# A change to a kernel

A Trainium2 kernel in raw Bass. Each change is traced through the code before it is run; then its result is given, and at the end why.

## The inputs

From the reference program:

~~~python
kernel_name = 'mk_adaln_ffn_d2_seqx_r4_a1afc7'
~~~

The reference program's inputs, by name, type and shape:

~~~text
x: float32 [32, 64, 1024]
cond_128: float32 [32, 128]
fside_S_0: float32 [64]
L0_cond_weight: float32 [64, 16, 9]
L0_cond_c_weight: float32 [64, 128]
L0_ffn_weight: float32 [1024, 1024]
L0_ffn_bias: float32 [1024]
L0_ffn_lora_A: float32 [3, 16, 1024]
L0_ffn_lora_B: float32 [3, 1024, 16]
L0_ffn_lora_start_indices: int32 [4]
L1_cond_W0: float32 [128, 128]
L1_cond_b0: float32 [128]
L1_cond_W1: float32 [128, 128]
L1_cond_b1: float32 [128]
L1_cond_W2: float32 [128, 8]
L1_cond_b2: float32 [8]
L1_cond_weight: float32 [8, 64, 64, 1]
L1_cond_bias_k: float32 [8, 64]
L1_ffn_A: float32 [64, 16, 1024]
L1_ffn_B: float32 [64, 1024, 16]
L1_ffn_Wr: float32 [64, 1024]
~~~

## The kernel

This version passes the check below. Parts that the changes do not touch are left out, as marked.

~~~python
from contextlib import ExitStack
import concourse.bass as bass
from concourse import mybir
F32 = mybir.dt.float32
F32R = mybir.dt.float32r
I32 = mybir.dt.int32
ALU = mybir.AluOpType
ACT = mybir.ActivationFunctionType
AX_X = mybir.AxisListType.X
P = 128
NB, C, L = 32, 64, 1024
GROUPS = 4
GB = NB // GROUPS
NT = GB * C // P
TOK = NT * P
CG, CI, TAPS = 4, 16, 9
PH = 8
Q = L // PH
NCH = L // P
HALF = 512
KR_E, RANK, TOPK = 64, 16, 16
LORA = 3 * 16
FIRST = (("ident", 128), ("cond", 32), ("c_weight", 64), ("fside", 1), ("frow", 64), ("b0", 1), ("b1", 1), ("w2", 8), ("b2", 8))
LATER = (("mix_b", 64), ("batch_row", 32), ("adapter", 1), ("one", 1), ("mix_w", 512))
LORA_LO = 64
LORA_M = LORA_LO + LORA
KC = 8
PIECES = 24
SLOTS = 4
RAWS = 2
ITEMS = 24
QUARTER = TOK // 2
STEPS = 36
RAW = {0: 0, 1: 1, 2: 2, 3: 3, 8: 6, 9: 7, **{n: n - 6 for n in range(14, 22)}, 22: 16, 23: 17, 24: 18, 25: 19,
       32: 22, 33: 23}
RAWS_G = len(RAW)
KEPT = {4: 0, 5: 1, 6: 4, 7: 5, 10: 2, 11: 3, 12: 6, 13: 7,
        26: 14, 27: 15, 28: 8, 29: 9, 30: 12, 31: 13, 34: 10, 35: 11}
RAW_AT = {n: r for r, n in enumerate([*RAW, STEPS, STEPS + 1, STEPS + 2, STEPS + 3])}
S1, S2, S3, S4 = 0, 1, 2, 3
CHUNKS = (4, 5, 6, 7, 0, 1, 2, 3)
LAG = 3
WARM_UP = 12
GATES = 4
NEG = -3.0e38
def adaln_ffn_kernel(nc, conv_x, x, taps, pieces, first_consts, hidden_w, later_consts, lora_a, lora_b,
                     starts, wr, expand, spread, out):
    with ExitStack() as ctx:
        def sb(name, shape, dt=F32):
            return ctx.enter_context(nc.sbuf_tensor(name, shape, dt))
        def sem(name):
            return ctx.enter_context(nc.semaphore(name))
        raw = sb("raw", [P, RAWS, L])
        piece_hi = sb("piece_hi", [P, SLOTS, L], F32R)
        piece_lo = sb("piece_lo", [P, SLOTS, L], F32R)
        x1 = sb("x1", [P, NT, L])
        conv_in = sb("conv_in", [P, GB, CG, Q + 1])
        u_hi = sb("u_hi", [P, NCH, TOK], F32R)
        u_lo = sb("u_lo", [P, NCH, TOK], F32R)
        v_hi = sb("v_hi", [P, NCH, TOK], F32R)
        v_lo = sb("v_lo", [P, NCH, TOK], F32R)
        work = sb("work", [P, NCH, TOK])
        partial = sb("partial", [P, 2, HALF])
        toep = sb("toep", [P, CG, 2, P])
        ones = sb("ones", [P, P])
        cond_bc = sb("cond_bc", [P, GB, C])
        mixb_bc = sb("mixb_bc", [P, GB, C])
        agg = sb("agg", [P, NT, C])
        agg_part = sb("agg_part", [P, NT, C])
        blockdiag = sb("blockdiag", [P, NT, P])
        lora_a_r = sb("lora_a_r", [P, PH, LORA_M], F32R)
        lora_m1 = sb("lora_m1", [P, L], F32R)
        lora_m2 = sb("lora_m2", [P, L], F32R)
# ... lines 74 to 79 left out
        left = sb("left", [P, 2, NT, KR_E])
# ... lines 81 to 95 left out
        def columns(tile, names, name):
            at = 0
            for n, w in names:
                if n == name:
                    return tile[:, at:at + w]
                at += w
# ... lines 102 to 115 left out
        banks = [ctx.enter_context(nc.psum_tensor(f"bank{i}", [P, HALF], F32)) for i in range(8)]
        s_first = sem("s_first")
        s_hidden_w = sem("s_hidden_w")
        s_taps = [sem(f"s_taps{cg}") for cg in range(CG)]
# ... lines 120 to 156 left out
        s_stored = [sem(f"s_stored{i}") for i in range(4)]
        s_f = sem("s_f")
        s_o = sem("s_o")
        s_cond_bc = sem("s_cond_bc")
        s_piece_hi = sem("s_piece_hi")
        s_piece_lo = sem("s_piece_lo")
        s_piece_used = sem("s_piece_used")
        s_convin = [sem(f"s_convin{t}") for t in range(NT)]
        s_conv = sem("s_conv")
        s_lora_h = sem("s_lora_h")
        s_lora_masked = sem("s_lora_masked")
        s_lora_s = sem("s_lora_s")
        s_lora_lo = sem("s_lora_lo")
        s_ffn = sem("s_ffn")
        s_fin = sem("s_fin")
        s_bd = sem("s_bd")
        s_mix = sem("s_mix")
        s_item = sem("s_item")
        s_hi = sem("s_hi")
# ... lines 176 to 189 left out
        gates = nc.dram_tensor("gates", (KR_E, TOK), F32, kind="Internal").ap()
        kept = nc.dram_tensor("kept", (16, 2, P, L), F32, kind="Internal").ap()
        def raw_landed(eng, g, r):
            eng.wait_ge(s_raw[r % RAWS], g * (16 * 10) + 16 * (r // RAWS - 1))
        def step_used(eng, g, n):
            if n < 14:
                eng.wait_ge(s_win, g * 42 + (3 * (n // 2) + (1, 3)[n % 2] - 42))
            elif n < 22:
                eng.wait_ge(s_h, g * NCH + n - 13)
            else:
                eng.wait_ge(s_win, g * 42 + (3 * (n // 2 - 4) + (1, 3)[n % 2] - 42))
        def piece_used(eng, n):
            if 8 <= n < 16:
                eng.wait_ge(s_h, n - 7)
            elif n in (19, 23):
                eng.wait_ge(s_fin, n - 15)
            else:
                eng.wait_ge(s_piece_used, (n if n < 8 else n - 8 - (n > 19)) + 1)
        def won(eng, g, stage, prod, s):
            eng.wait_ge(s_win, g * 42 + (21 * stage + 3 * prod + 2 + s - 42))
        def u_conv(u, b):
            return u[:, :, b * C:(b + 1) * C].rearrange("p j (g o) -> p g j o", g=CG)
        def quarter(th, kh):
            return work[:, 4 * kh:4 * kh + 4, th * QUARTER:(th + 1) * QUARTER]
        def sum_part(part, i):
            return part[:, 2 * i:2 * i + 2, :].rearrange("p a (b c) -> p (a b) c", c=QUARTER)
        def weights(tile, i):
            return tile[:, 2 * i:2 * i + 2, :].rearrange("p a n -> p (a n)")
        def raw_first(n):
            return partial[:, :, :].rearrange("p s n -> p (s n)") if n % 3 == 2 else raw[:, n % 3, :]
        def raw_weights(unit, i):
            if unit == 0:
                return weights(work, i)
            return conv_in[:, :, :, :].rearrange("p b g q -> p (b g q)")[:, i * L:(i + 1) * L]
        def kept_hi(unit, i):
            return weights((v_hi, u_hi, v_hi, u_hi)[unit], i)
        def kept_lo(unit, i):
            return weights((v_lo, u_lo, v_lo, u_lo)[unit], i)
        def load_taps(eng, cg):
            tap, ci = CI, taps.shape[2] * CI
            windows = bass.AP(taps.tensor, taps.offset + cg * CI * ci, [[tap, PH], [ci, CI], [1, 2 * P]])
            eng.dma_start(toep[:, cg].rearrange("r h n -> r (h n)"), windows).then_inc(s_taps[cg], 16)
        def settled(eng):
            eng.sem_inc(s_settled, 1)
        CONV0, MIX0, H0 = 0, 8, 16
        CONV_BANKS = (2, 3, 6, 7, 2, 3, 6, 7)
        FIRST_H_BANKS = (0, 1, 2, 3, 5, 7, 4, 6)
        H_BANKS = (2, 3, 6, 7, 4, 5, 2, 3)
        block = ctx.enter_context(nc.Block())
        @block.sync
        def _(sp):
            def load_raw(r, piece):
                sp.dma_start(raw[:, r % RAWS, :], pieces[piece]).then_inc(s_raw[r % RAWS], 16)
            def load_conv_in(g, t):
                sp.dma_start(conv_in[:, 2 * t:2 * t + 2].rearrange("p b g q -> p (b g q)"),
                             conv_x[bass.ds(g, 1), t].rearrange("a p n -> (a p) n")).then_inc(s_convin[t], 16)
            def load_x(g, th, h):
                cols = slice(h * HALF, (h + 1) * HALF)
                sp.dma_start(x1[:, 2 * th:2 * th + 2, cols],
                             x[g:g + 1, 2 * th:2 * th + 2, :, cols].rearrange("a t p n -> p (a t) n")
                             ).then_inc(s_x[2 * th + h], 16)
            def next_x(g, th, h):
                sp.wait_ge(s_stored[2 * th + h], g * 32 + 32)
                load_x(g + 1, th, h)
            def store(g, t, h, read):
                sp.wait_ge(s_o, g * 22 + read)
                cols = slice(h * HALF, (h + 1) * HALF)
                sp.dma_start(out[bass.ds(g, 1), t, :, cols].rearrange("a p n -> (a p) n"),
                             x1[:, t, cols]).then_inc(s_stored[2 * (t // 2) + h], 16)
            def fetch(g, n):
                step_used(sp, g, n - SLOTS)
                sp.dma_start(piece_hi[:, n % SLOTS, :].bitcast(F32), kept[KEPT[n], 0]).then_inc(s_fetched[n % SLOTS], 16)
                sp.dma_start(piece_lo[:, n % SLOTS, :].bitcast(F32), kept[KEPT[n], 1]).then_inc(s_fetched[n % SLOTS], 16)
            def lo_done(r_lo):
                sp.wait_ge(s_piece_lo, r_lo)
            def cond_bias(g):
                sp.wait_ge(s_item, g * ITEMS + CONV0 + GB)
                sp.dma_start(cond_bc[:, :, :].rearrange("p b c -> p (b c)"),
                             spread[0:1, bass.ds((g + 1) * GB * C, GB * C)].to_broadcast([P, GB * C])
                             ).then_inc(s_cond_bc, 16)
            def mix_bias(g):
                sp.wait_ge(s_item, g * ITEMS + MIX0 + NCH)
                sp.dma_start(mixb_bc[:, :, :].rearrange("p b c -> p (b c)"),
                             spread[1:2, bass.ds((g + 1) * GB * C, GB * C)].to_broadcast([P, GB * C])
                             ).then_inc(s_mixb_bc, 16)
            def first_raw(n):
                sp.dma_start(raw_first(n), pieces[n]).then_inc(s_raw[n % 3], 16)
            def load_weights(unit, i):
                piece = (0, 0, 16, 16)[unit] + (0, 4, 2, 6)[i] + unit % 2
                sp.dma_start(raw_weights(unit, i), pieces[piece]).then_inc(s_comb_in[i], 16)
            def keep_weights(unit, step):
                i = (0, 1, 3, 2)[step]
                at = (0, 0, 8, 8)[unit] + 2 * step + unit % 2
                sp.wait_ge(s_comb_lo, 4 * unit + step + 1)
                sp.dma_start(kept[at, 0], kept_hi(unit, i).bitcast(F32)).then_inc(s_comb[i], 16)
                sp.dma_start(kept[at, 1], kept_lo(unit, i).bitcast(F32)).then_inc(s_comb[i], 16)
            load_conv_in(0, 0)
            load_taps(sp, 1)
# ... lines 288 to 300 left out
            def first_group():
                def next_raw(n):
                    lo_done(n - 2 + (n >= 26))
                    if n < PIECES:
                        first_raw(n)
                    else:
                        load_raw(n, n - PIECES)
                next_raw(3)
                next_raw(4)
                sp.wait_ge(s_lo, CONV0 + GB)
                for i in range(4):
                    load_weights(0, i)
# ... lines 313 to 374 left out
                def next_raw(n):
                    r = RAW_AT[n]
                    lo_done(g * RAWS_G + (3 + r))
                    load_raw(r, RAW[n % STEPS])
# ... lines 379 to 454 left out
        def _(pool):
# ... lines 456 to 461 left out
            def adapters():
                step = 0
                def then(ins, wait=True):
                    nonlocal step
                    ins.then_inc(s_adapter, 1)
                    step += 1
                    if wait:
                        pool.wait_ge(s_adapter, step)
# ... lines 470 to 497 left out
            def onto_diagonal():
                for b in range(2):
                    rows = slice(b * C, (b + 1) * C)
                    pool.tensor_copy(blockdiag[rows, :, rows], agg[rows, :, :]).then_inc(s_bd, 1)
            adapters()
            pool.wait_ge(s_att, 4)
# ... lines 504 to 507 left out
            for g in range(GROUPS):
                pool.wait_ge(s_conv, g * GB + 1)
                onto_diagonal()
                if g < GROUPS - 1:
# ... lines 512 to 519 left out
            def split_raw(g, n):
                r = RAW_AT[n]
                raw_landed(act, g, r)
                act.activation(piece_hi[:, n % SLOTS, :], raw[:, r % RAWS, :], ACT.Copy).then_inc(s_piece_hi, 1)
            def split_hi(g, item, to, of):
                act.wait_ge(s_item, g * ITEMS + item + 1)
                act.activation(to, of, ACT.Copy).then_inc(s_hi, 1)
            def conv_hi(g, b):
                split_hi(g, CONV0 + b, u_conv(u_hi, b), u_conv(work, b))
            def sums_hi(g, at):
                for i, done in ((S1, 1), (S2, 3), (S4, 4), (S3, 4)):
                    act.wait_ge(s_sum, g * 8 - 8 + at + done)
                    of = (quarter(1, 1), quarter(0, 0), quarter(1, 0), quarter(0, 1))[i]
                    act.activation(sum_part(v_hi, i), of, ACT.Copy).then_inc(s_sum_hi, 1)
            def first_product(g, stage, to):
                if stage:
                    act.wait_ge(s_f, g * 24 + 24)
                else:
                    act.wait_ge(s_o, g * 22)
                for s in range(2):
                    won(act, g, stage, 0, s)
                    act.activation(partial[:, s, :], banks[to[s]][:, :], ACT.Copy).then_inc(s_partial, 1)
            def lora_parts(g):
                act.wait_ge(s_lora_masked, g + 1)
                act.activation(lora_s1[0:LORA_M, :], lora_h[0:LORA_M, :], ACT.Identity,
                               bias=ecol[0:LORA_M, 0:1]).then_inc(s_lora_s, 1)
                act.activation(lora_s2[LORA_LO:LORA_M, :], lora_h[0:LORA, :], ACT.Copy).then_inc(s_lora_s, 1)
            def score_out(g, bank):
                act.wait_ge(s_score, g + 1)
                act.activation(score_t[:, :], banks[bank][:, :], ACT.Copy).then_inc(s_score_t, 1)
            def gates_exp(g):
                act.wait_ge(s_topk, 7 * g + 3)
                for t in range(NT):
                    act.activation(expd[:, t, :], left[:, 1, t, :], ACT.Exp,
                                   bias=stat[:, 0, t:t + 1]).then_inc(s_exp, 1)
            def gates_out(g, bank):
                act.wait_ge(s_gate_t, g + 1)
                act.activation(gate_t, banks[bank][0:KR_E, :], ACT.Copy).then_inc(s_gate_hi, 1)
                act.wait_ge(s_gate_hi, g + 1)
                act.dma_start(gates, gate_t).then_inc(s_gates_out, 16)
            def spread_gates(c):
                rows = gates[c * 8:(c + 1) * 8, None, :].to_broadcast([8, RANK, TOK])
                act.dma_start(gate_x[:, c % GATES, :], rows).then_inc(s_gate_x[c % GATES], 16)
            def gated_hi(g, c):
                split_hi(g, H0 + c, u_hi[:, c, :], work[:, c, :])
                if c + GATES < NCH:
                    spread_gates(c + GATES)
            def combined_hi(unit, step):
                i = (0, 1, 3, 2)[step]
                act.wait_ge(s_comb_sum, 4 * unit + step + 1)
                act.activation(kept_hi(unit, i), raw_weights(unit, i), ACT.Copy).then_inc(s_comb_hi, 1)
            def first_group():
                def hidden(n):
                    act.wait_ge(s_p_hid, n + 1)
                    if n == 0:
                        act.wait_ge(s_first, 16)
                    act.activation(hid[:, n, :], banks[0][:, 0:NB], ACT.Gelu, bias=(b0s, b1s)[n]).then_inc(s_hid, 1)
                def spread_first():
                    act.wait_ge(s_p_ctx_bc, 1)
                    act.activation(cond_bc[:, :, :].rearrange("p b c -> p (b c)"), banks[1][:, :],
                                   ACT.Copy).then_inc(s_ctx_bc, 1)
                def biases_out(n, ready, step, done):
                    act.wait_ge(ready, step)
                    act.dma_start(spread[n:n + 1, :].rearrange("a (b c) -> (a b) c", c=C), biases[:, n, :]).then_inc(done, 16)
                def mix_bias():
                    act.wait_ge(s_out_mixb, 16)
                    act.dma_start(mixb_bc[:, :, :].rearrange("p b c -> p (b c)"),
                                  spread[1:2, 0:GB * C].to_broadcast([P, GB * C])).then_inc(s_mixb_bc, 16)
                def logits_exp():
                    act.wait_ge(s_att, 1)
                    act.activation(att[:, 0, :], banks[2][0:NB, 0:KC], ACT.Exp, bias=attstat[:, 0:1],
                                   accum_out=attstat[:, 1:2]).then_inc(s_att_exp, 1)
                def const_hi(n):
                    if n != 2:
                        act.wait_ge((s_lora_a, s_lora_b, None, s_wr)[n], 16)
                    if n == 0:
                        act.wait_ge(s_ones, 4)
                    to, of = ((lora_a_r[:, :, 0:LORA], lora_a_raw), (lora_m1[:, :], lora_b_stage),
                              (lora_m2[0:LORA_LO, :], x1[0:LORA_LO, 1, :]), (wr_r[:, :, 0:KR_E], wr_raw))[n]
                    act.activation(to, of, ACT.Copy).then_inc(s_const_hi, 1)
                def split_first(n):
                    act.wait_ge(s_raw[n % 3], 16 * (n // 3 + 1))
                    if n >= SLOTS:
                        piece_used(act, n - SLOTS)
                    act.activation(piece_hi[:, n % SLOTS, :], raw_first(n), ACT.Copy).then_inc(s_piece_hi, 1)
# ... lines 605 to 675 left out
                def next_split(n):
                    step_used(act, g, n - SLOTS)
                    split_raw(g, n)
# ... lines 679 to 729 left out
        def _(dve):
            dve.wait_ge(s_ones, 4)
            def split_raw(g, n):
                r = RAW_AT[n]
                dve.wait_ge(s_piece_hi, g * RAWS_G + (5 + r))
                dve.tensor_tensor(piece_lo[:, n % SLOTS, :], raw[:, r % RAWS, :],
                                  piece_hi[:, n % SLOTS, :].bitcast(F32), ALU.subtract).then_inc(s_piece_lo, 1)
            def split_lo(g, item, to, of, hi):
                dve.wait_ge(s_hi, g * ITEMS + item + 1)
                dve.tensor_tensor(to, of, hi, ALU.subtract).then_inc(s_lo, 1)
            def conv_item(b, bank):
                bias = cond_bc[:, b:b + 1, :].rearrange("p a (g o) -> p (a g) o", g=CG)
                dve.tensor_tensor(u_conv(work, b),
                                  banks[bank][:, :].rearrange("p (g j o) -> p g j o", g=CG, j=PH),
                                  bias[:, :, None, :].to_broadcast([P, CG, PH, CI]), ALU.add).then_inc(s_item, 1)
            def conv_lo(g, b):
                split_lo(g, CONV0 + b, u_conv(u_lo, b), u_conv(work, b), u_conv(u_hi, b).bitcast(F32))
            def masked(g, bank):
                dve.wait_ge(s_lora_h, g + 1)
                mask = lora_mask[0:LORA_M, bass.ds(g * GB, GB)]
                dve.tensor_tensor(lora_h[0:LORA_M, :].rearrange("p (b c) -> p b c", b=GB),
                                  banks[bank][0:LORA_M, :].rearrange("p (b c) -> p b c", b=GB),
                                  mask[:, :, None].to_broadcast([LORA_M, GB, C]), ALU.mult).then_inc(s_lora_masked, 1)
            def lora_rest(g):
                dve.wait_ge(s_lora_s, 2 * g + 1)
                dve.wait_ge(s_lora_masked, g + 1)
                dve.tensor_tensor(lora_s2[0:LORA, :], lora_h[0:LORA, :], lora_s1[0:LORA, :].bitcast(F32),
                                  ALU.subtract).then_inc(s_lora_lo, 1)
            def add(of, t, h, done):
                half = x1[:, t, h * HALF:(h + 1) * HALF]
                dve.tensor_tensor(half, half, of, ALU.add).then_inc(done, 1)
            def add_partial(bank, s, done):
                dve.tensor_tensor(partial[:, s, :], partial[:, s, :], banks[bank][:, :], ALU.add).then_inc(done, 1)
            def mix_item(g, i, c, bank):
                dve.wait_ge(s_mix, g * NCH + i + 1)
                dve.tensor_tensor(work[:, c, :], banks[bank][:, :], mixb_bc[:, :, :].rearrange("p b c -> p (b c)"),
                                  ALU.add).then_inc(s_item, 1)
            def mix_lo(g, i, c):
                split_lo(g, MIX0 + i, v_lo[:, c, :], work[:, c, :], v_hi[:, c, :].bitcast(F32))
# ... lines 769 to 810 left out
            def gated(g, c, bank):
                dve.wait_ge(s_h, g * NCH + c + 1)
                dve.wait_ge(s_gate_x[c % GATES], g * (16 * NCH // GATES) + 16 * (c // GATES + 1))
                dve.tensor_tensor(work[:, c, :], banks[bank][:, :], gate_x[:, c % GATES, :], ALU.mult).then_inc(s_item, 1)
            def gated_lo(g, c):
                split_lo(g, H0 + c, u_lo[:, c, :], work[:, c, :], u_hi[:, c, :].bitcast(F32))
# ... lines 817 to 829 left out
            def combined_lo(unit, step):
                i = (0, 1, 3, 2)[step]
                dve.wait_ge(s_comb_hi, 4 * unit + step + 1)
                dve.tensor_tensor(kept_lo(unit, i), raw_weights(unit, i), kept_hi(unit, i).bitcast(F32),
                                  ALU.subtract).then_inc(s_comb_lo, 1)
            def first_group():
                def context():
                    dve.wait_ge(s_first, 16)
                    dve.wait_ge(s_p_ctx, 1)
                    dve.tensor_scalar(ctx_t[0:C, :], banks[3][0:C, 0:GB], fs[0:C], None, ALU.add).then_inc(s_ctx, 1)
                    dve.wait_ge(s_ctx, 1)
                    dve.tensor_tensor(diag, ident[0:C, None, 0:C].to_broadcast([C, GB, C]),
                                      ctx_t[0:C, :, None].to_broadcast([C, GB, C]), ALU.mult).then_inc(s_ctx, 1)
                def rest_of_context():
                    dve.wait_ge(s_p_ctx, 2)
                    dve.tensor_copy(biases[:, 0, :], banks[2][0:NB, 0:C]).then_inc(s_ctx, 1)
                def softmax_max():
                    dve.wait_ge(s_p_logit, 1)
                    dve.tensor_reduce(attstat[:, 0:1], banks[2][0:NB, 0:KC], AX_X, ALU.max, negate=True).then_inc(s_att, 1)
                def softmax():
                    dve.wait_ge(s_att_exp, 1)
                    dve.reciprocal(attstat[:, 2:3], attstat[:, 1:2]).then_inc(s_att, 1)
                    dve.wait_ge(s_att, 2)
                    dve.tensor_scalar(att[:, 1, :], att[:, 0, :], attstat[:, 2:3], None, ALU.mult).then_inc(s_att, 1)
                    dve.wait_ge(s_att, 3)
                    dve.tensor_tensor(att_diag[0:NB], ident[0:NB, 0:NB, None].to_broadcast([NB, NB, KC]),
                                      att[:, 1, None, :].to_broadcast([NB, NB, KC]), ALU.mult).then_inc(s_mixb, 1)
                def mix_weights():
                    dve.wait_ge(s_p_att, 1)
                    dve.tensor_copy(att_t[0:KC, :], banks[6][0:KC, 0:NB]).then_inc(s_mixb, 1)
                    dve.wait_ge(s_p_att, 2)
                    both = banks[5][:, 0:NB * KC].rearrange("p (t b k) -> p t b k", b=2, k=KC)
                    dve.tensor_copy(att_pair[0:C], both[0:C, :, 0, :])
                    dve.tensor_copy(att_pair[C:P], both[C:P, :, 1, :]).then_inc(s_att, 1)
                def mix_bias():
                    dve.wait_ge(s_p_att, 3)
                    dve.tensor_copy(biases[:, 1, :], banks[4][0:NB, 0:C]).then_inc(s_mixb, 1)
                def const_lo(n):
                    dve.wait_ge(s_const_hi, (1, 2, 4)[n])
                    to, of, hi = ((lora_a_r[:, :, LORA_LO:LORA_M], lora_a_raw, lora_a_r[:, :, 0:LORA]),
                                  (lora_m2[LORA_LO:P, :], x1[LORA_LO:P, 1, :], lora_m1[LORA_LO:P, :]),
                                  (wr_r[:, :, KR_E:P], wr_raw, wr_r[:, :, 0:KR_E]))[n]
                    dve.tensor_tensor(to, of, hi.bitcast(F32), ALU.subtract).then_inc(s_const_lo, 1)
                def split_first(n):
                    dve.wait_ge(s_piece_hi, n + 1)
                    dve.tensor_tensor(piece_lo[:, n % SLOTS, :], raw_first(n),
                                      piece_hi[:, n % SLOTS, :].bitcast(F32), ALU.subtract).then_inc(s_piece_lo, 1)
                for b in range(GB):
                    if b == 0:
                        context()
                    dve.wait_ge(s_conv, b + 1)
                    if b == 0:
                        dve.wait_ge(s_ctx_bc, 1)
# ... lines 883 to 978 left out
            def group(g, last):
                def sums(at):
                    step = g * 8 - 8 + at
                    dve.tensor_tensor(quarter(1, 1), quarter(1, 0), quarter(1, 1), ALU.add).then_inc(s_sum, 1)
                    dve.tensor_tensor(quarter(1, 0), quarter(0, 0), quarter(1, 0), ALU.subtract).then_inc(s_sum, 1)
                    dve.wait_ge(s_sum, step + 2)
                    dve.tensor_tensor(quarter(0, 0), quarter(1, 1), quarter(0, 0), ALU.subtract).then_inc(s_sum, 1)
                    dve.wait_ge(s_sum, step + 3)
                    dve.tensor_tensor(quarter(0, 1), quarter(0, 1), quarter(0, 0), ALU.subtract).then_inc(s_sum, 1)
                def sum_lo(at, i):
                    done = (1, 2, 4, 3)[i]
                    dve.wait_ge(s_sum_hi, g * 8 - 8 + at + done)
                    of = (quarter(1, 1), quarter(0, 0), quarter(1, 0), quarter(0, 1))[i]
                    dve.tensor_tensor(sum_part(v_lo, i), of, sum_part(v_hi, i).bitcast(F32),
                                      ALU.subtract).then_inc(s_sum_lo, 1)
                def first_product(stage, s):
                    dve.wait_ge(s_partial, g * 4 + (2 * stage + s - 3))
                def read(done, step):
                    dve.wait_ge(done, g * (24 if done is s_f else 22) + step)
                def ffn_done(step):
                    dve.wait_ge(s_ffn, g * 8 + step)
                def x_loaded(th, h):
                    dve.wait_ge(s_x[2 * th + h], g * 16 + 16)
                dve.wait_ge(s_cond_bc, g * 16)
                dve.wait_ge(s_lo, g * ITEMS)
                if g > 1:
                    dve.wait_ge(s_sum_lo, g * 8 - 8)
                for b in range(GB):
                    dve.wait_ge(s_conv, g * GB + b + 1)
                    conv_item(b, CONV_BANKS[b])
                    if b:
                        conv_lo(g, b - 1)
                    if b == 1:
                        split_raw(g, 3)
                conv_lo(g, GB - 1)
                dve.wait_ge(s_lo, g * ITEMS + CONV0 + GB)
                sums(0)
                x_loaded(0, 0)
# ... lines 1017 to 1077 left out
                for n in range(17, 22):
                    split_raw(g, n)
                dve.wait_ge(s_lo, g * ITEMS + H0)
                for c in range(0, 6, 2):
                    gated(g, c, H_BANKS[c])
# ... lines 1083 to 1096 left out
                split_raw(g, 25)
                dve.wait_ge(s_lo, g * ITEMS + ITEMS)
                sums(4)
                for s in range(2):
# ... lines 1101 to 1154 left out
        def _(pe):
            pe.wait_ge(s_ones, 1)
            for _ in range(WARM_UP):
                pe.matmul(banks[7][:, 0:P], ones[:, :], ones[:, :], start=True, stop=True)
            def product(to, left_hi, left_lo, right_hi, right_lo, first, last):
                pe.matmul(to, left_hi, right_hi, start=first, stop=False)
                pe.matmul(to, left_hi, right_lo, start=False, stop=False)
                return pe.matmul(to, left_lo, right_hi, start=False, stop=last)
            def split_done(g, item):
                pe.wait_ge(s_lo, g * ITEMS + item + 1)
            def columns_piece(n, c):
                return (piece_hi[:, n % SLOTS, c * HALF:(c + 1) * HALF], piece_lo[:, n % SLOTS, c * HALF:(c + 1) * HALF])
            def conv(b, bank, cg):
                for h in range(2):
                    mm = pe.matmul(banks[bank][:, cg * P:(cg + 1) * P], conv_in[:, b, cg, h:h + Q],
                                   toep[:, cg, 1 - h, :], start=(h == 0), stop=(h == 1))
                return mm
            def lora_first(g, bank):
                for k in range(NCH):
                    for part in (u_hi, u_lo):
                        mm = pe.matmul(banks[bank][0:LORA_M, :], lora_a_r[:, k, :], part[:, k, :],
                                       start=(k == 0 and part is u_hi), stop=(k == NCH - 1 and part is u_lo))
                mm.then_inc(s_lora_h, 1)
            def lora_second(h, t, bank, start):
                pe.matmul(banks[bank][:, :], lora_s1[0:LORA_M, t * P:(t + 1) * P],
                          lora_m1[0:LORA_M, h * HALF:(h + 1) * HALF], start=start, stop=False)
                pe.matmul(banks[bank][:, :], lora_s2[0:LORA_M + 1, t * P:(t + 1) * P],
                          lora_m2[0:LORA_M + 1, h * HALF:(h + 1) * HALF], start=False,
                          stop=True).then_inc(s_ffn, 1)
            def mix(c, bank):
                for t in range(NT):
                    mm = pe.matmul(banks[bank][:, t * P:(t + 1) * P], x1[:, t, c * P:(c + 1) * P],
                                   blockdiag[:, t, :], start=True, stop=True)
                mm.then_inc(s_mix, 1)
            def score(g, i, c, bank):
                split_done(g, MIX0 + i)
                pe.matmul(banks[bank][:, :], wr_r[:, c, :], v_hi[:, c, :], start=(i == 0), stop=False)
                mm = pe.matmul(banks[bank][:, :], wr_r[:, c, :], v_lo[:, c, :], start=False, stop=(i == NCH - 1))
                if i == NCH - 1:
                    mm.then_inc(s_score, 1)
            def h_part(c, n, bank, ks, order):
                for k in ks:
                    cols = slice(k * P, (k + 1) * P)
                    mm = product(banks[bank][:, :], piece_hi[:, n % SLOTS, cols], piece_lo[:, n % SLOTS, cols],
                                 v_hi[:, k, :], v_lo[:, k, :], k == order[0], k == order[-1])
                if ks[-1] == order[-1]:
                    mm.then_inc(s_h, 1)
            def score_transposed(g, bank):
                pe.wait_ge(s_score_t, g + 1)
                for t in range(NT):
                    mm = pe.transpose(banks[bank][:, t * P:(t + 1) * P], score_t[:, t * P:(t + 1) * P], ident)
                mm.then_inc(s_score_n, 1)
            def gate_transposed(g, bank):
                for t in range(NT):
                    pe.wait_ge(s_gate, g * NT + t + 1)
                    settled(pe)
                    mm = pe.transpose(banks[bank][0:KR_E, t * P:(t + 1) * P], gate[:, t, :], ident)
                mm.then_inc(s_gate_t, 1)
            def first_group():
                def context():
                    pe.wait_ge(s_first, 16)
                    pe.matmul(banks[3][0:C, 0:GB], cw_t, cond_t[:, 0:GB], start=True, stop=True).then_inc(s_p_ctx, 1)
                def hidden(n):
                    if n == 0:
                        pe.wait_ge(s_hidden_w, 16)
                    if n:
                        pe.wait_ge(s_hid, 1)
                    pe.matmul(banks[0][:, 0:NB], (w0s, w1s)[n], (cond_t, hid[:, 0, :])[n], start=True,
                              stop=True).then_inc(s_p_hid, 1)
                def rest_of_context():
                    pe.matmul(banks[2][0:NB, 0:C], cond_t, cw_t, start=True, stop=False)
                    pe.matmul(banks[2][0:NB, 0:C], ones[0:1, 0:NB], frow[0:1, :], start=False,
                              stop=True).then_inc(s_p_ctx, 1)
                def logits():
                    pe.wait_ge(s_hid, 2)
                    pe.wait_ge(s_ctx, 3)
                    pe.matmul(banks[2][0:NB, 0:KC], hid[:, 1, :], w2s, start=True, stop=False)
                    pe.matmul(banks[2][0:NB, 0:KC], ones[0:1, 0:NB], b2s[0:1, :], start=False,
                              stop=True).then_inc(s_p_logit, 1)
                def mix_weights():
                    pe.wait_ge(s_mixb, 1)
                    pe.wait_ge(s_item, CONV0 + 7)
                    pe.transpose(banks[6][0:KC, 0:NB], att[:, 1, :], ident[0:NB, 0:NB]).then_inc(s_p_att, 1)
                    pe.matmul(banks[5][:, 0:NB * KC], ones[0:NB, :], att_diag[0:NB].rearrange("p b k -> p (b k)"),
                              start=True, stop=True).then_inc(s_p_att, 1)
                def mix_bias():
                    pe.wait_ge(s_mixb, 2)
                    pe.wait_ge(s_later, 16)
                    pe.wait_ge(s_item, CONV0 + 5)
                    pe.matmul(banks[4][0:NB, 0:C], att_t[0:KC, :], mixb[0:KC, :], start=True, stop=True).then_inc(s_p_att, 1)
                def piece_ready(n):
                    pe.wait_ge(s_piece_lo, n + 1)
                def ffn_piece(n):
                    h, j = n // 4, n % 4
                    piece_ready(n)
                    for t in range(NT):
                        if n == 0:
                            split_done(0, CONV0 + 2 * t + 1)
                        for c in range(2):
                            k = 2 * j + c
                            mm = product(banks[4 * h + t][:, :], u_hi[:, k, t * P:(t + 1) * P],
                                         u_lo[:, k, t * P:(t + 1) * P], *columns_piece(n, c), k == 0, False)
                        if t == NT - 1:
                            mm.then_inc(s_piece_used, 1)
                        if j == 3:
                            if t == 0:
                                pe.wait_ge(s_lora_s, 2)
                                pe.wait_ge(s_lora_lo, 1)
                                if h == 0:
                                    pe.wait_ge(s_const_hi, 3)
                                    pe.wait_ge(s_const_lo, 2)
                            lora_second(h, t, 4 * h + t, False)
                order = tuple(range(NCH))
                def h_of(c, ks):
                    if ks[0] == 0:
                        piece_ready(8 + c)
                        if c == 7:
                            pe.wait_ge(s_gate_hi, 1)
                    h_part(c, 8 + c, FIRST_H_BANKS[c], ks, order)
                for b in range(GB):
                    if b % 2 == 0:
                        pe.wait_ge(s_convin[b // 2], 16)
                    if b >= 4:
                        pe.wait_ge(s_item, CONV0 + b - 3)
                    for cg in range(CG):
                        if b == 0:
                            pe.wait_ge(s_taps[cg], 16)
                        mm = conv(b, 4 + b % 4, cg)
                    mm.then_inc(s_conv, 1)
                    if b == 0:
                        context()
                        hidden(0)
                    if b == 1:
                        pe.wait_ge(s_ctx, 2)
                        pe.matmul(banks[1][:, :], ones[0:C, :], diag.rearrange("p b c -> p (b c)"), start=True,
                                  stop=True).then_inc(s_p_ctx_bc, 1)
                        rest_of_context()
                    if b == 2:
# ... lines 1293 to 1309 left out
                for i in range(NCH + LAG):
                    if i < NCH:
# ... lines 1312 to 1316 left out
                        if i >= 3:
                            pe.wait_ge(s_item, MIX0 + i - 2)
                        mix(i, 1 + i % 3)
                    if i >= LAG:
# ... lines 1321 to 1332 left out
                for n in range(16, PIECES):
                    h, j = (n - 16) // 4, n % 4
                    piece_ready(n)
                    if n == 16:
                        pe.wait_ge(s_item, H0 + 4)
                    if h == 0:
                        split_done(0, H0 + 2 * j + 1)
                    for t in range(NT):
# ... lines 1341 to 1344 left out
                        if j < 3 and t == NT - 1:
                            mm.then_inc(s_piece_used, 1)
                        if j == 3:
                            mm.then_inc(s_fin, 1)
            def group(g):
                def raw_ready(n):
                    pe.wait_ge(s_piece_lo, g * RAWS_G + (5 + RAW_AT[n]))
                def fetched(n):
                    mine = [m for m in KEPT if m % SLOTS == n % SLOTS]
                    pe.wait_ge(s_fetched[n % SLOTS], g * (32 * len(mine)) + 32 * (mine.index(n) + 1 - len(mine)))
                def block_of(th, kh):
                    return lambda part, k, s: part[:, 4 * kh + k, (2 * th + s) * P:(2 * th + s + 1) * P]
                def sum_of(i):
                    return lambda part, k, s: part[:, 2 * i + k // 2, (2 * (k % 2) + s) * P:(2 * (k % 2) + s + 1) * P]
                def winograd(n, to, hi, lo, rows, stop):
                    for j in range(2):
                        if n + j in RAW:
                            raw_ready(n + j)
                        else:
                            fetched(n + j)
                        for s in range(2):
                            for c in range(2):
                                k = 2 * j + c
                                mm = product(banks[to[s]][:, :], rows(hi, k, s), rows(lo, k, s),
                                             *columns_piece(n + j, c), k == 0, stop and k == 3)
                            if j or s:
                                mm.then_inc(s_win, 1)
                def sum_ready(step):
                    pe.wait_ge(s_sum_lo, g * 8 + (step - 8))
                for b in range(GB):
                    if b % 2 == 0:
                        pe.wait_ge(s_convin[b // 2], g * 16 + 16)
                    if b == 0:
                        pe.wait_ge(s_o, g * 22 - 12)
                    if b == 2:
                        pe.wait_ge(s_o, g * 22 - 8)
                    if b >= 4:
                        pe.wait_ge(s_item, g * ITEMS + CONV0 + b - 3)
                    for cg in range(CG):
                        mm = conv(b, CONV_BANKS[b], cg)
                    mm.then_inc(s_conv, 1)
                split_done(g, CONV0 + 3)
                pe.wait_ge(s_o, g * 22 - 6)
                winograd(0, (4, 5), u_hi, u_lo, block_of(0, 0), True)
                pe.wait_ge(s_item, g * ITEMS + CONV0 + 8)
                winograd(2, (6, 7), u_hi, u_lo, block_of(0, 1), False)
                split_done(g, CONV0 + 7)
                pe.wait_ge(s_o, g * 22)
                lora_first(g, 0)
                sum_ready(1)
# ... lines 1395 to 1417 left out
                def h_of(c, ks):
                    if ks[0] == 0 and c:
                        raw_ready(14 + c)
                    if c >= 6 and ks[0] == 0:
                        pe.wait_ge(s_item, g * ITEMS + H0 + c - 5)
                    h_part(c, 14 + c, H_BANKS[c], ks, CHUNKS if c == 0 else range(NCH))
                for i in range(NCH + LAG):
                    if i < NCH:
# ... lines 1426 to 1430 left out
                        if i >= 3:
                            pe.wait_ge(s_item, g * ITEMS + MIX0 + i - 2)
                        mix(CHUNKS[i], (6, 7, 4)[i % 3])
                    if i >= LAG:
# ... lines 1435 to 1445 left out
                split_done(g, H0 + 3)
                pe.wait_ge(s_item, g * ITEMS + H0 + 4)
                winograd(22, (6, 7), u_hi, u_lo, block_of(0, 0), True)
                split_done(g, H0 + 7)
# ... lines 1450 to 1452 left out
                sum_ready(5)
                pe.wait_ge(s_item, g * ITEMS + ITEMS)
                winograd(28, (2, 3), v_hi, v_lo, sum_of(S1), True)
                sum_ready(6)
# ... lines 1457 to 1467 left out
def kernel(x, cond_128, fside_S_0, L0_cond_weight, L0_cond_c_weight, L0_ffn_weight, L0_ffn_bias,
# ... lines 1469 to 1475 left out
    conv_x = padded.reshape(GROUPS, NT, 2, CG, CI, Q + 1, PH).transpose(0, 1, 6, 4, 2, 3, 5)[:, :, ::-1]
    taps = np.asarray(L0_cond_weight).reshape(CG, CI, CI, TAPS).transpose(0, 2, 3, 1)[:, :, ::-1, :]
    taps = np.pad(taps, ((0, 0), (0, 0), (PH - 1, PH - 1), (0, 0)))
# ... lines 1479 to 1483 left out
    rows = np.arange(P)
    adapter = (rows % LORA_LO) // RANK
    def side_by_side(names, parts):
        for (name, width), part in zip(names, parts, strict=True):
            assert part.shape[1] == width, name
        return np.concatenate([np.pad(v, ((0, P - v.shape[0]), (0, 0))) for v in parts], axis=1)
# ... lines 1490 to 1493 left out
    arrays = {
# ... lines 1495 to 1504 left out
        "later_consts": side_by_side(LATER, [
            np.asarray(L1_cond_bias_k), np.tile(np.arange(NB, dtype=np.float32), (P, 1)),
# ... lines 1507 to 1512 left out
        "expand": np.tile(np.repeat(np.eye(KR_E, dtype=np.float32), RANK, axis=1), (2, 1)),
# ... lines 1514 to 1516 left out
    for name, v in arrays.items():
        arrays[name] = v = np.ascontiguousarray(v)
        aps[name] = nc.dram_tensor(name, v.shape, mybir.dt.from_np(v.dtype), kind="ExternalInput").ap()
    out = nc.dram_tensor("out", (GROUPS, NT, P, L), F32, kind="ExternalOutput").ap()
    spread = nc.dram_tensor("spread", (2, NB * C), F32, kind="Internal").ap()
# ... lines 1522 to 1525 left out
~~~

## The check

Each version is built for the chip and then run in the instruction-level simulator with its race detector on. The run must end, and the outputs must be finite and agree with the reference within bounds. A version can fail by a data race, a semaphore race, a deadlock, NaN or inf, wrong values, a read of memory that it has not written, or a refusal by the build. The simulator fills memory that was never written with NaN and refuses most reads of bytes that still belong to an earlier tile.

## Change 1, to the kernel above

~~~diff
--- before.py
+++ after.py
@@ -54,14 +54,14 @@
         piece_hi = sb("piece_hi", [P, SLOTS, L], F32R)
         piece_lo = sb("piece_lo", [P, SLOTS, L], F32R)
         x1 = sb("x1", [P, NT, L])
-        conv_in = sb("conv_in", [P, GB, CG, Q + 1])
+        conv_in = sb("conv_in", [P, GB * CG * (Q + 1) + 1])
         u_hi = sb("u_hi", [P, NCH, TOK], F32R)
         u_lo = sb("u_lo", [P, NCH, TOK], F32R)
         v_hi = sb("v_hi", [P, NCH, TOK], F32R)
         v_lo = sb("v_lo", [P, NCH, TOK], F32R)
         work = sb("work", [P, NCH, TOK])
         partial = sb("partial", [P, 2, HALF])
-        toep = sb("toep", [P, CG, 2, P])
+        toep = sb("toep", [P, CG, 2 * P])
         ones = sb("ones", [P, P])
         cond_bc = sb("cond_bc", [P, GB, C])
         mixb_bc = sb("mixb_bc", [P, GB, C])
@@ -163,6 +163,7 @@
         s_piece_used = sem("s_piece_used")
         s_convin = [sem(f"s_convin{t}") for t in range(NT)]
         s_conv = sem("s_conv")
+        s_conv_edge = sem("s_conv_edge")
         s_lora_h = sem("s_lora_h")
         s_lora_masked = sem("s_lora_masked")
         s_lora_s = sem("s_lora_s")
@@ -220,15 +221,19 @@
         def raw_weights(unit, i):
             if unit == 0:
                 return weights(work, i)
-            return conv_in[:, :, :, :].rearrange("p b g q -> p (b g q)")[:, i * L:(i + 1) * L]
+            return conv_in[:, i * L:(i + 1) * L]
         def kept_hi(unit, i):
             return weights((v_hi, u_hi, v_hi, u_hi)[unit], i)
         def kept_lo(unit, i):
             return weights((v_lo, u_lo, v_lo, u_lo)[unit], i)
+        def half_rows(half):
+            return slice(half * (P // 2), (half + 1) * (P // 2))
         def load_taps(eng, cg):
             tap, ci = CI, taps.shape[2] * CI
-            windows = bass.AP(taps.tensor, taps.offset + cg * CI * ci, [[tap, PH], [ci, CI], [1, 2 * P]])
-            eng.dma_start(toep[:, cg].rearrange("r h n -> r (h n)"), windows).then_inc(s_taps[cg], 16)
+            for half in range(2):
+                windows = bass.AP(taps.tensor, taps.offset + cg * CI * ci + half * (PH // 2) * tap + (1 - half) * C,
+                                  [[tap, PH // 2], [ci, CI], [1, 3 * C]])
+                eng.dma_start(toep[half_rows(half), cg, half * C:(half + 3) * C], windows).then_inc(s_taps[cg], 16)
         def settled(eng):
             eng.sem_inc(s_settled, 1)
         CONV0, MIX0, H0 = 0, 8, 16
@@ -241,8 +246,11 @@
             def load_raw(r, piece):
                 sp.dma_start(raw[:, r % RAWS, :], pieces[piece]).then_inc(s_raw[r % RAWS], 16)
             def load_conv_in(g, t):
-                sp.dma_start(conv_in[:, 2 * t:2 * t + 2].rearrange("p b g q -> p (b g q)"),
-                             conv_x[bass.ds(g, 1), t].rearrange("a p n -> (a p) n")).then_inc(s_convin[t], 16)
+                width = 2 * CG * (Q + 1)
+                for half in range(2):
+                    at = t * width + 1 - half
+                    sp.dma_start(conv_in[half_rows(half), at:at + width],
+                                 conv_x[g, t, half_rows(half), :]).then_inc(s_convin[t], 16)
             def load_x(g, th, h):
                 cols = slice(h * HALF, (h + 1) * HALF)
                 sp.dma_start(x1[:, 2 * th:2 * th + 2, cols],
@@ -1004,7 +1012,7 @@
                 if g > 1:
                     dve.wait_ge(s_sum_lo, g * 8 - 8)
                 for b in range(GB):
-                    dve.wait_ge(s_conv, g * GB + b + 1)
+                    dve.wait_ge(s_conv, g * GB + b // 2 * 2 + 2)
                     conv_item(b, CONV_BANKS[b])
                     if b:
                         conv_lo(g, b - 1)
@@ -1164,11 +1172,20 @@
                 pe.wait_ge(s_lo, g * ITEMS + item + 1)
             def columns_piece(n, c):
                 return (piece_hi[:, n % SLOTS, c * HALF:(c + 1) * HALF], piece_lo[:, n % SLOTS, c * HALF:(c + 1) * HALF])
-            def conv(b, bank, cg):
-                for h in range(2):
-                    mm = pe.matmul(banks[bank][:, cg * P:(cg + 1) * P], conv_in[:, b, cg, h:h + Q],
-                                   toep[:, cg, 1 - h, :], start=(h == 0), stop=(h == 1))
-                return mm
+            def conv_middle(b, bank, cg):
+                at = (b * CG + cg) * (Q + 1) + 1
+                pe.matmul(banks[bank][:, cg * P:(cg + 1) * P], conv_in[:, at:at + Q], toep[:, cg, C:3 * C],
+                          start=(cg == 0), stop=False, skip_group_check=True)
+            def conv_left(b, bank, cg):
+                at = (b * CG + cg) * (Q + 1)
+                rows = half_rows(1)
+                return pe.matmul(banks[bank][:, cg * P:cg * P + C], conv_in[rows, at:at + Q],
+                                 toep[rows, cg, 3 * C:4 * C], start=False, stop=(cg == CG - 1), skip_group_check=True)
+            def conv_right(b, bank, cg):
+                at = (b * CG + cg) * (Q + 1) + 2
+                rows = half_rows(0)
+                return pe.matmul(banks[bank][:, cg * P + C:(cg + 1) * P], conv_in[rows, at:at + Q],
+                                 toep[rows, cg, 0:C], start=False, stop=(cg == CG - 1), skip_group_check=True)
             def lora_first(g, bank):
                 for k in range(NCH):
                     for part in (u_hi, u_lo):
@@ -1244,6 +1261,11 @@
                     pe.matmul(banks[4][0:NB, 0:C], att_t[0:KC, :], mixb[0:KC, :], start=True, stop=True).then_inc(s_p_att, 1)
                 def piece_ready(n):
                     pe.wait_ge(s_piece_lo, n + 1)
+                def last_right():
+                    pe.wait_ge(s_conv_edge, GB)
+                    for cg in range(CG):
+                        mm = conv_right(GB - 1, 4 + (GB - 1) % 4, cg)
+                    mm.then_inc(s_conv, 1)
                 def ffn_piece(n):
                     h, j = n // 4, n % 4
                     piece_ready(n)
@@ -1256,6 +1278,8 @@
                                          u_lo[:, k, t * P:(t + 1) * P], *columns_piece(n, c), k == 0, False)
                         if t == NT - 1:
                             mm.then_inc(s_piece_used, 1)
+                        if n == 0 and t == 0:
+                            last_right()
                         if j == 3:
                             if t == 0:
                                 pe.wait_ge(s_lora_s, 2)
@@ -1273,14 +1297,22 @@
                     h_part(c, 8 + c, FIRST_H_BANKS[c], ks, order)
                 for b in range(GB):
                     if b % 2 == 0:
-                        pe.wait_ge(s_convin[b // 2], 16)
+                        pe.wait_ge(s_convin[b // 2], 32)
                     if b >= 4:
                         pe.wait_ge(s_item, CONV0 + b - 3)
                     for cg in range(CG):
                         if b == 0:
-                            pe.wait_ge(s_taps[cg], 16)
-                        mm = conv(b, 4 + b % 4, cg)
-                    mm.then_inc(s_conv, 1)
+                            pe.wait_ge(s_taps[cg], 32)
+                        conv_middle(b, 4 + b % 4, cg)
+                    if b:
+                        pe.wait_ge(s_conv_edge, b)
+                    for cg in range(CG):
+                        left = conv_left(b, 4 + b % 4, cg)
+                        if b:
+                            right = conv_right(b - 1, 4 + (b - 1) % 4, cg)
+                    left.then_inc(s_conv_edge, 1)
+                    if b:
+                        right.then_inc(s_conv, 1)
                     if b == 0:
                         context()
                         hidden(0)
@@ -1371,18 +1403,31 @@
                                 mm.then_inc(s_win, 1)
                 def sum_ready(step):
                     pe.wait_ge(s_sum_lo, g * 8 + (step - 8))
-                for b in range(GB):
-                    if b % 2 == 0:
-                        pe.wait_ge(s_convin[b // 2], g * 16 + 16)
-                    if b == 0:
-                        pe.wait_ge(s_o, g * 22 - 12)
-                    if b == 2:
-                        pe.wait_ge(s_o, g * 22 - 8)
-                    if b >= 4:
-                        pe.wait_ge(s_item, g * ITEMS + CONV0 + b - 3)
-                    for cg in range(CG):
-                        mm = conv(b, CONV_BANKS[b], cg)
-                    mm.then_inc(s_conv, 1)
+                for four in range(0, GB, 4):
+                    for b in range(four, four + 4):
+                        if b % 2 == 0:
+                            pe.wait_ge(s_convin[b // 2], g * 32 + 32)
+                        if b == 0:
+                            pe.wait_ge(s_o, g * 22 - 12)
+                        if b == 2:
+                            pe.wait_ge(s_o, g * 22 - 8)
+                        if b >= 4:
+                            pe.wait_ge(s_item, g * ITEMS + CONV0 + b - 3)
+                        for cg in range(CG):
+                            conv_middle(b, CONV_BANKS[b], cg)
+                    for b in (four, four + 2):
+                        for cg in range(CG):
+                            left = conv_left(b, CONV_BANKS[b], cg)
+                            right = conv_right(b + 1, CONV_BANKS[b + 1], cg)
+                        left.then_inc(s_conv_edge, 1)
+                        right.then_inc(s_conv_edge, 1)
+                    for b in (four, four + 2):
+                        pe.wait_ge(s_conv_edge, g * GB + (b + 2))
+                        for cg in range(CG):
+                            left = conv_left(b + 1, CONV_BANKS[b + 1], cg)
+                            right = conv_right(b, CONV_BANKS[b], cg)
+                        left.then_inc(s_conv, 1)
+                        right.then_inc(s_conv, 1)
                 split_done(g, CONV0 + 3)
                 pe.wait_ge(s_o, g * 22 - 6)
                 winograd(0, (4, 5), u_hi, u_lo, block_of(0, 0), True)
~~~

### Trace

1. The hunks, in order.
- `conv_in` becomes flat, `[P, 8*4*129+1]` = `[128, 4129]`, one fp32 column more. `toep` becomes `[P, CG, 256]`, the same bytes.
- New semaphore `s_conv_edge`.
- `raw_weights` slices the flat `conv_in`.
- `half_rows` is added. `load_taps` issues two DMAs of 64 partitions and 192 columns, so `s_taps[cg]` gains 32.
- `load_conv_in` issues two DMAs; half 0 lands at offset +1, half 1 at +0; `s_convin[t]` gains 32.
- The DVE `group` wait on `s_conv` becomes `g*GB + b//2*2 + 2`.
- `conv` is split into `conv_middle` (128 rows), `conv_left` (rows 64:128) and `conv_right` (rows 0:64).
- `last_right` is added, called in `ffn_piece` at `n == 0 and t == 0`.
- The PE first-group loop delays the right edge of b, and its `s_conv` increment, to trip b+1.
- The PE `group` loop works in fours, with `s_conv_edge` between pairings.

2. Are the taps values right? In the old layout row r = (ph, ci) holds window columns n = 0..255. Old h=0 used n 128..255 with input shift 0, and old h=1 used n 0..127 with shift 1. Row ph, column n reads padded tap index ph + n//16. The padded length is 9+14 = 23, with nonzero indices 7..15. For ph 0..3, n//16 must lie in 4..15, so n is in 64..255. For ph 4..7, n//16 lies in 0..11, so n is in 0..191. Half 0 starts at `(1 - half) * C` = 64 and lands at toep columns 0..191. Half 1 starts at n=0 and lands at columns 64..255. Every nonzero tap is loaded.

3. Do the matmuls pair taps and shifts as before? Let base = (b*4+cg)*129. Half 0 stores input q at base+1+q, and half 1 stores it at base+q.
- Middle reads from base+1: shift 0 for half 0, shift 1 for half 1. Toep columns 64..191 hold n 128..255 for half 0 (old h=0) and n 0..127 for half 1 (old h=1).
- Left reads half 1 from base, shift 0, toep 192..255 = n 128..191, into output columns 0..63: the old h=0 term.
- Right reads half 0 from base+2, shift 1, toep 0..63 = n 64..127, into output columns 64..127: the old h=1 term.

The sums match the old ones.

4. Unwritten bytes? Half 0 never gets toep columns 192..255, and only left reads them, on rows 64:128. Half 1 never gets columns 0..63, and only right reads them, on rows 0:64. In `conv_in`, half 0 covers 1..4128 and half 1 covers 0..4127. For b=7, cg=3, base = 3999: middle reads 4000..4127, right reads 4001..4128 on half 0, left reads 3999..4126 on half 1. For b=1, cg=3, right reads up to 903+2+127 = 1032, the last column of t=0's half-0 write (1..1032). No read leaves its own t's write.

5. PSUM flags: `start=(cg == 0)` only. The Trainium skill, page "PSUM — Partial Sum Buffer", states that the first-matmul flag clears the bits of the whole bank on the written quadrants, and that later matmuls overwrite where the bit is clear and add where it is set. Middles cg 1..3 overwrite their own columns, and the edges then add. No `start=True` matmul on the same bank is printed between the middle of b and the right edge of b, up to b=6.

6. Row tiles in one bank? That page warns that different row tiles must not write one bank at the same time. First group, trip b: left(b) writes bank 4+b%4, right(b-1) writes bank 4+(b-1)%4. Right(b-1) follows `pe.wait_ge(s_conv_edge, b)`, which left(b-1) raises on completion. In `group`, g=1, four=0: the edge count enters at 8 and climbs to 12. The wait for b=0 is 10 and for b=2 is 12; for four=4 they are 14 and 16. Each wait covers the opposite tile of those banks. `s_conv` gains 8 per group, and DVE waits for both increments of a pair.

7. `group` bank reuse: `CONV_BANKS` = 2,3,6,7 twice. Middle(4) waits `s_item >= g*24+1`, which needs `s_conv >= g*8+2`, raised inside four=0. Middle(7) needs item 4, also from four=0. No cycle arises.

8. First group, progress up to b=7. Middle(b≥4) waits `s_item >= b-3`, the item of batch b-4, which needs `s_conv >= b-3`. That value is raised in trip b-3. The loop ends with `s_conv` = 7. Trip 0 now raises no `s_conv`, but `context()` on DVE comes before its wait, and PE trip 1 raises `s_conv` = 1 before `pe.wait_ge(s_ctx, 2)`. That chain holds.

9. Does the late `s_conv` = 8 form a cycle? It is raised only in `last_right`, after `ffn_piece(0)` at t=0. That trip waits for `piece_ready(0)` (`s_piece_lo >= 1`) and `split_done(0, 1)` (`s_lo >= 2`). The latter is the split of items 0 and 1. DVE stops at `dve.wait_ge(s_conv, 8)` for b=7, so a cycle would arise, for example, with `split_first(0)` placed after that wait, or with a PE wait on item 8 ahead of `ffn_piece(0)`. The printed `mix_weights` waits `s_item >= 7` and `mix_bias` waits `s_item >= 5`; both are met with `s_conv` = 7. Lines 883 to 978 and 1293 to 1309, which fix these orders, are left out, so no cycle is shown.

10. Banks around `last_right`. At n=0, h=0, the products go to `banks[t]`, 0..3, and t=0 uses bank 0. `last_right` writes bank 4+7%4 = 7, after `s_conv_edge >= 8`. The printed helpers write bank 6 and bank 5 (`mix_weights`) and bank 4 (`mix_bias`), not bank 7, so they leave the bits of bank 7. Bank 7 is next written by `ffn_piece(4)`; before it, t=3 of n=0 waits `split_done(0, 7)`, `s_lo >= 8`, which follows the DVE read of bank 7. DVE reads bank 7 only after `s_conv` = 8.

11. Writers over `conv_in`. `load_weights` for units above 0 writes columns up to 4095. The printed SP order puts `sp.wait_ge(s_lo, CONV0 + GB)` ahead of weight loads, and `s_lo` = 8 follows `last_right`. Next-group loads: t's half-0 write covers t*1032+1..(t+1)*1032, the same batches as before, so neighbouring DMAs do not overlap per half. Their guarding waits are left out. Pool's `s_conv >= g*8+1` still follows PE's `s_o` wait at b=0.

12. Legality. Left takes both operands from partition 64, a valid row-tile start by the Trainium skill, page "TensorE: Matmul & The Clock Gate"; output starts at partition 0, 128 wide. Operand offsets are whole fp32 elements. `conv_x[g, t, ...]` takes a Python integer g in the printed call, `load_conv_in(0, 0)`. `conv_in` grows by 4 bytes per partition; the total cannot be formed.

13. Weighing. Values, coverage, counts and flags agree, and no printed line gives a certain fault. The riskiest new access is right(b) into the bank that left(b) wrote from the other row tile, closed by `pe.wait_ge(s_conv_edge, b)` and `pe.wait_ge(s_conv_edge, g * GB + (b + 2))`. Next comes the 128-row middle followed by a 64-row edge in one bank with queue order only, then a possible cycle around `last_right` in lines left out. The forecast is a pass.

Verdict before the run: it passes the check (chance of passing: 72 in 100).

### Result

The version passed the check. It also gave the right result on a Trainium2 chip.

## Why change 1 passed

A near version failed with a data race:

~~~text
PsumBankConflict: PSUM bank conflict (core 0): PE WRITE(bank4) and the earlier PE WRITE(bank4) both use PSUM bank 4, partitions 0-31, and nothing orders them: the earlier instruction is PE instruction #20 and engine PE is only synchronized with PE instructions through #0. PSUM collision: two Tensor Engine matmuls from different row tiles (stationary operands at SBUF partitions 64 and 0, tiling mode 64x128) write the same PSUM bank quadrant (partitions 0-127 and 0-127) without ordering. The PE array runs different row tiles of one tiling mode concurrently; on trn2 this is NRT error 1004 (PSUM_COLLISION) at 4 or more fp32 columns per matmul and silently wrong sums at 1-2 columns.
[cut]
~~~

From that version to this one (the hunks that bear on the fault; one other is left out):

~~~diff
--- before.py
+++ after.py
@@ -164,4 +164,5 @@
         s_convin = [sem(f"s_convin{t}") for t in range(NT)]
         s_conv = sem("s_conv")
+        s_conv_edge = sem("s_conv_edge")
         s_lora_h = sem("s_lora_h")
         s_lora_masked = sem("s_lora_masked")
@@ -1262,4 +1263,5 @@
                     pe.wait_ge(s_piece_lo, n + 1)
                 def last_right():
+                    pe.wait_ge(s_conv_edge, GB)
                     for cg in range(CG):
                         mm = conv_right(GB - 1, 4 + (GB - 1) % 4, cg)
@@ -1303,10 +1305,13 @@
                             pe.wait_ge(s_taps[cg], 32)
                         conv_middle(b, 4 + b % 4, cg)
+                    if b:
+                        pe.wait_ge(s_conv_edge, b)
                     for cg in range(CG):
-                        conv_left(b, 4 + b % 4, cg)
+                        left = conv_left(b, 4 + b % 4, cg)
                         if b:
-                            mm = conv_right(b - 1, 4 + (b - 1) % 4, cg)
+                            right = conv_right(b - 1, 4 + (b - 1) % 4, cg)
+                    left.then_inc(s_conv_edge, 1)
                     if b:
-                        mm.then_inc(s_conv, 1)
+                        right.then_inc(s_conv, 1)
                     if b == 0:
                         context()
@@ -1413,11 +1418,15 @@
                     for b in (four, four + 2):
                         for cg in range(CG):
-                            conv_left(b, CONV_BANKS[b], cg)
-                            conv_right(b + 1, CONV_BANKS[b + 1], cg)
+                            left = conv_left(b, CONV_BANKS[b], cg)
+                            right = conv_right(b + 1, CONV_BANKS[b + 1], cg)
+                        left.then_inc(s_conv_edge, 1)
+                        right.then_inc(s_conv_edge, 1)
                     for b in (four, four + 2):
+                        pe.wait_ge(s_conv_edge, g * GB + (b + 2))
                         for cg in range(CG):
                             left = conv_left(b + 1, CONV_BANKS[b + 1], cg)
                             right = conv_right(b, CONV_BANKS[b], cg)
-                        right.then_inc(s_conv, 2)
+                        left.then_inc(s_conv, 1)
+                        right.then_inc(s_conv, 1)
                 split_done(g, CONV0 + 3)
                 pe.wait_ge(s_o, g * 22 - 6)
~~~

The change splits each convolution product into `conv_middle` on 128 rows, `conv_left` on `half_rows(1)` and `conv_right` on `half_rows(0)`. The two edges of one batch come from different row tiles and add into the same bank. The deciding rule is in the Trainium skill, page "PSUM — Partial Sum Buffer", and the message repeats it: different row tiles must not write one bank at the same time, and software must order them.

The near version has no `s_conv_edge`. Its message names two PE writes to bank 4 with stationary operands at partitions 64 and 0. Bank 4 is `4 + b % 4` for b = 0, so the pair is likely a `conv_left(0, ...)` of trip 0 and a `conv_right(0, ...)` of trip 1, with only queue order between them. Each edge writes 64 fp32 columns, in the range for which the message gives error 1004 on trn2.

In this version `left.then_inc(s_conv_edge, 1)` sits on the last left matmul, and `pe.wait_ge(s_conv_edge, b)` precedes the right edge of b - 1. `last_right` waits for 8. In `group`, at g = 1 the count climbs from 8 to 12 and then to 16, and `pe.wait_ge(s_conv_edge, g * GB + (b + 2))` asks for 10, 12, 14 and 16, each covering both banks of its pair. This version also gave the right result on the chip.

The trace in hindsight. Step 6 decided it: it named the row-tile rule and recounted the `s_conv_edge` waits 10, 12, 14 and 16, the lines that the near version lacks. Step 9 left the cycle around `last_right` open on left-out lines; the run ended, so that cycle does not exist. Step 10 checked only printed helpers for writes to bank 7, and step 11 rested on left-out waits for the next group's loads; the pass settles both for the check. The doubt of step 13, a 128-row middle followed by a 64-row edge with queue order only, raised no conflict in the simulator, and the chip run gave the right result.

To carry over. When a change splits a matmul into operands that start at different partitions (here 64 and 0) in one tiling mode and both write one PSUM bank quadrant, check that PE passes a wait that covers the earlier matmul, or an explicit drain, before the other row tile writes that bank. Recount the wait values for every bank and trip, the deferred last edge included.
